# A change to a kernel

A Trainium2 kernel in raw Bass. Each change is traced through the code before it is run; then its result is given, and at the end why.

## The inputs

The reference program's inputs, by name, type and shape:

~~~text
x: float32 [16, 100, 512]
ctx_2048: float32 [16, 361, 512]
mask_BxS2_bk0: bool [16, 361]
g_xattn: float32 [1]
g_ffn: float32 [1]
L0_xattn_norm_w: float32 [512]
L0_xattn_wq: float32 [512, 512]
L0_xattn_wk: float32 [512, 512]
L0_xattn_wv: float32 [512, 512]
L0_xattn_wo: float32 [512, 512]
L0_xattn_wg: float32 [512, 512]
L0_ffn_gate_up_packed: int32 [2816, 64]
L0_ffn_gate_up_scales: float16 [4, 2816]
L0_ffn_down_packed: int32 [512, 176]
L0_ffn_down_scales: float16 [11, 512]
~~~

## The kernel

This version passes the check below. Parts that the changes do not touch are left out, as marked.

~~~python
from contextlib import ExitStack
import numpy as np
import concourse.bass as bass
from concourse import mybir
F32, F32R, BF16, F16 = mybir.dt.float32, mybir.dt.float32r, mybir.dt.bfloat16, mybir.dt.float16
I32, I16, U8 = mybir.dt.int32, mybir.dt.int16, mybir.dt.uint8
ALU = mybir.AluOpType
ACT = mybir.ActivationFunctionType
AXIS_X = mybir.AxisListType.X
B, L, D = 16, 100, 512
M = 361
HEADS, HD = 16, 32
KT = D // 128
NB = 4
GROUPS = B // NB
GT = NB * L
HG = 4
HPG = HEADS // HG
TAIL = 96
KC = NB * TAIL
CHUNK = 128
CHUNKS = KC // CHUNK
STEPS = HEADS
SEGMENTS = (((0, 96, 0), (96, 32, 1)), ((0, 64, 0), (64, 64, 1)), ((0, 32, 0), (32, 32, 1), (64, 64, 1)))
VW = HD + 2
HALF = D // 2
VALUES_SET = 2 + sum(len(rows) for rows in SEGMENTS)
FF = 1408
FT = FF // 128
TOKENS = B * L
TG = 320
FGROUPS = TOKENS // TG
ROWS = (128, 128, 64)
OTILES = tuple(min(128, TOKENS - n) for n in range(0, TOKENS, 128))
RING = 2 * TG
TILES_BESIDE = [[n for n, rows in enumerate(OTILES) if TG * (j - 1) < 128 * n + rows <= TG * j] for j in range(FGROUPS + 1)]
FP4_UNIT = 16384.0
MASKED = 1e30
KINDS = "uduudu"
PIECES = len(KINDS) * (GROUPS - 1)
UP_PIECES, DOWN_PIECES = KINDS.count("u") * (GROUPS - 1), KINDS.count("d") * (GROUPS - 1)
LEFT = [sum(1 if k == "u" else 2 for k in KINDS[:q]) for q in range(len(KINDS) + 1)]
LN_EPS, RMS_EPS = 1e-5, 1e-6
def build(nc, x, ctx_tail, ctx_full, mask, mask_tail, g_xattn, g_ffn, norm_w, wq, wk, wv, wo, wg,
          packed, gu_scales, dn_scales, identity, shifts, x1_dram, gu_dram, dn_dram, out):
    es = ExitStack()
    with es:
        def sem(name):
            return es.enter_context(nc.semaphore(name))
        def sb(stack, name, shape, dt):
            return stack.enter_context(nc.sbuf_tensor(name, shape, dt))
# ... lines 52 to 65 left out
        rstd = sb(es, "rstd", [128, 4], F32)
        phase_a, phase_b, setup_a = ExitStack(), ExitStack(), ExitStack()
        W, raw = {}, {}
        def weight(name):
            hi = sb(phase_a, f"{name}_hi", [128, KT, D], F32R)
            with ExitStack() as arrival:
                raw[name] = sb(arrival, f"{name}_raw", [128, KT, D], F32)
            W[name] = [hi, sb(phase_a, f"{name}_lo", [128, KT, D], F32R)]
# ... lines 74 to 98 left out
        oT = [sb(phase_a, f"oT_{half}", [128, HG, GT], F32R) for half in ("hi", "lo")]
        gate = [sb(phase_a, f"gate{b}", [L, D], F32) for b in range(NB)]
        words = [sb(phase_a, f"words{s}", [128, D], I32) for s in range(2)]
        fp4 = sb(phase_a, "fp4", [128, D], I32)
        scale = sb(phase_a, "scale", [128, 2 * D], F16)
        scale_a = sb(phase_a, "scale_a", [128, 2 * D], F16)
        left = [sb(phase_a, f"left{s}", [128, 2 * D], F32R) for s in range(2)]
        phase_a.close()
        wgu = [sb(phase_b, f"wgu{t}", [128, KT, 256], F32R) for t in range(FT)]
        wdn = [[sb(phase_b, f"wdn{c}_{half}", [128, D], F32R) for half in ("hi", "lo")] for c in range(FT)]
        xb = sb(phase_b, "xb", [128, 3, D], F32)
        mT = [[sb(phase_b, f"mT{s}_{half}", [128, KT, TG], F32R) for half in ("hi", "lo")] for s in range(2)]
        part = [[[sb(phase_b, f"part{s}_{i}{h}", [128, TG], F32) for h in range(2)] for i in ("gate", "up")] for s in range(2)]
        tgate = [sb(phase_b, f"tgate{s}", [128, TG], F32) for s in range(2)]
        hidden = [sb(phase_b, f"hidden{s}", [128, TG], F32) for s in range(2)]
        hT = [sb(phase_b, f"hT_{half}", [128, FT, RING], F32R) for half in ("hi", "lo")]
        yo = [sb(phase_b, f"yo{s}", [128, D], F32) for s in range(2)]
        mn = [sb(phase_b, f"mn{m}", [128, D], F32) for m in range(3)]
        xr = [sb(phase_b, f"xr{s}", [128, D], F32) for s in range(2)]
        ssq = sb(phase_b, "ssq", [128, 2], F32)
        ms = sb(phase_b, "ms", [128, 2], F32)
        rrms = sb(phase_b, "rrms", [128, 2], F32)
        coef_y = sb(phase_b, "coef_y", [128, 2], F32)
        phase_b.close()
        bank = [es.enter_context(nc.psum_tensor(f"bank{i}", [128, 512], F32)) for i in range(8)]
        PJ, SC, PT, PV = bank[0:2], bank[2:6], bank[6], bank[7]
        FLAGS = bank[7]
        s_ident = sem("identity_loaded")
        s_shift, s_scales = sem("shifts_loaded"), sem("gate_up_scales_loaded")
        s_mask = sem("mask_loaded")
        s_normw = sem("norm_w_loaded")
# ... lines 130 to 161 left out
        s_pa = sem("full_path_done")
        s_stored = sem("x1_all_stored")
        s_words, s_dscale = [sem(f"words_loaded{s}") for s in range(2)], sem("down_scales_loaded")
        s_scale, s_scaleb, s_shifted = sem("scale_cut"), sem("scale_last_bit"), sem("codes_shifted")
        s_dec, s_left, s_kept = sem("piece_decoded"), sem("piece_left"), [sem(f"piece_kept{s}") for s in range(2)]
        s_unit = sem("gate_up_scales_cast")
        s_wgu, s_wdn = [sem(f"gate_up_weight{t}") for t in range(FT)], sem("down_weights")
        s_xb = sem("x1_loaded")
        s_xr = [sem(f"x1_residual_loaded{s}") for s in range(2)]
        s_bln, s_bpow, s_mn = sem("ffn_ln_chain"), sem("ffn_rstd"), sem("mn_ready")
        s_mt, s_mthi, s_mtlo = sem("mT_ready"), sem("mT_hi"), sem("mT_lo")
        s_gu, s_ea, s_ed = sem("gate_up_ready"), sem("group_scaled_act"), sem("group_scaled_dve")
        s_gate_sum, s_up_sum = sem("gate_summed"), sem("up_summed")
        s_tg, s_sg, s_h, s_hhi, s_hlo = (sem(n) for n in ("tanh_gate", "silu_gate", "hidden_ready", "hidden_hi", "hidden_lo"))
        s_dn, s_sq, s_ms, s_rr, s_cy, s_yo = (sem(n) for n in ("down_chunk", "y_squared", "mean_square", "rrms_ready", "coef_ready", "out_ready"))
        s_out = [sem(f"out_stored{s}") for s in range(2)]
        block = es.enter_context(nc.Block())
        HI, LO = 0, 1
        def wait_apart(engine, semaphore, value):
            engine.wait_ge(semaphore, value)
            engine.sem_inc(s_apart, 1)
        ROUND, TURNED = (2, 3, 4, 5, 0), bank[1]
        TURN_AT = (5, 6, 7)
        def product_bank(j, t, i, k):
            return bank[ROUND[(2 * KT * (FT * j + t) + KT * i + k) % len(ROUND)]]
        def ring(first, count):
            return slice(first % RING, first % RING + count)
        def chunks_beside(j, t):
            chunks = [(n, c) for n in TILES_BESIDE[j] for c in range(FT)]
            per = len(TILES_BESIDE[j])
            return chunks[per * t:per * t + per]
        def tiles_done(j, t):
            if t == 0:
                j, t = j - 1, FT
            return [n for n, c in chunks_beside(j, t - 1) if c == FT - 1] if j > 0 else []
        def phase_barrier(engine):
            engine.sem_inc(s_pa, 1)
            engine.wait_ge(s_pa, 5)
        PASSES = ((HI, HI), (HI, LO), (LO, HI))
        def product(out_ap, lhs, rhs, tiles):
            last = None
            for t in range(tiles):
                for p, (a, b) in enumerate(PASSES):
                    last = nc.tensor.matmul(out_ap, lhs(a, t), rhs(b, t), start=t == 0 and p == 0,
                                            stop=t == tiles - 1 and p == 2)
            return last
        CYCLE = ["X0", "X1", "X2", "X3", "Q0", "K0", "T2", "A0", "A1", "A2", "Q1", "B0", "K1", "T3", "B1", "O0", "O1", "B2",
                 "Q2", "O2", "O3", "K2", "T0", "G0", "Q3", "K3", "G1", "T1", "G2", "G3"]
        OF_LAST = ("T2", "T3", "O0", "O1", "O2", "O3")
        SPLIT_JOBS = [n for n in CYCLE if n[0] in "XQKABT"]
        HEAD = ["X0", "X1", "X2", "X3", "Q0", "K0", "A0"]
        BESIDE = {0: ["Q1", "B0"], 1: ["K1", "T3", "B1"], 2: ["O0"], 3: ["O1", "B2"], 4: ["Q2", "O2"], 5: ["O3", "K2", "T0"],
                  6: ["G0"], 7: ["Q3"], 8: ["K3", "G1"], 9: ["T1", "G2"], 10: ["G3"], 11: ["X0", "X1"], 12: ["X2", "X3", "Q0"],
                  13: ["K0", "T2"], 14: ["A0"], 15: ["A1", "A2"]}
        LOOP_FROM, NEXT_FROM = 6, 11
        NORM_AT = {6: 0, 7: 1, 8: 2, 9: 3}
        CTX_AT = {9: (0, 1), 10: (2,), 11: (3,)}
        MASK_AT = 11
        AHEAD = 2
        SCORES_AT = 2
        PIECE_AT = {8 + q: q for q in range(len(KINDS))}
        STATS_AT, TURNED_AT = 12, {13: 0, 14: 1, 15: 2}
        FIRST_CYCLE = [n for n in CYCLE if n not in OF_LAST]
        LAST_CYCLE = [n for n in CYCLE if n in OF_LAST]
        SPLIT_OF_LAST = sum(n[0] == "T" for n in OF_LAST)
        def order(c):
            return {0: FIRST_CYCLE, GROUPS: LAST_CYCLE}.get(c, CYCLE) if isinstance(c, int) else CYCLE
        def job_bank(c, name):
            return PJ[order(c).index(name) % 2]
        def split_count(c, name):
            if isinstance(c, int) and c in (0, GROUPS):
                before = len(SPLIT_JOBS) * c - SPLIT_OF_LAST if c else 0
                return before + [n for n in order(c) if n in SPLIT_JOBS].index(name) + 1
            return len(SPLIT_JOBS) * c - SPLIT_OF_LAST + SPLIT_JOBS.index(name) + 1
        def exists(c, name):
            return not isinstance(c, int) or (1 <= c if name in OF_LAST else 0 <= c < GROUPS)
        def before_in_bank(c, name):
            at = order(c).index(name) - 2
            while at < 0:
                c = c - 1
                if isinstance(c, int) and c < 0:
                    return None
                at += len(order(c))
            return c, order(c)[at]
        def beside(g, i):
            jobs = [(g + 1 if i >= NEXT_FROM or n in OF_LAST and i > LOOP_FROM else g, n) for n in BESIDE[i]]
            return [job for job in jobs if exists(*job)]
        def step_ahead(g, i):
            g, i = (g, i + AHEAD) if i + AHEAD < STEPS else (g + 1, i + AHEAD - STEPS)
            return [(g, i)] if not isinstance(g, int) or g < GROUPS else []
        def scores_at(g, i):
            if i % HPG != SCORES_AT:
                return []
            g, hg = (g, i // HPG + 1) if i // HPG + 1 < HG else (g + 1, 0)
            return [(g, hg)] if not isinstance(g, int) or g < GROUPS else []
        def last_step(g, i):
            return (g, i - 1) if i else (g - 1, STEPS - 1)
        def value_cols(name, vh, rows, blk):
            c, half = int(name[1]), "AB".index(name[0])
            cols = slice(HPG * 2 * VW * half, HPG * 2 * VW * (half + 1))
            return vb[vh][rows, c, blk, cols].rearrange("p (h w) -> p h w", w=VW)[:, :, 0:HD]
        def wants_full(engine):
            engine.wait_ge(s_setup, SETUP)
            return engine.value_load(headkeep[0:1, 0:1], min_val=0, max_val=1)
        FULL_JOBS = [f"V{c}" for c in range(CHUNKS)] + ["X"] + [f"{k}{hg}" for hg in range(HG) for k in "KQT"]
        def full_count(b, name):
            return len(FULL_JOBS) * b + FULL_JOBS.index(name) + 1
        SETUP = 8
        FJ, FO = bank[0], bank[1]
        @block.sync
        def _(sp):
# ... lines 273 to 277 left out
            def load_weight(name, w):
                sp.dma_start(raw[name][:, :, :], w.rearrange("(k p) n -> p k n", p=128)).then_inc(s_w[name], 16)
            def load_tail_mask(g):
                sp.dma_start(mraw[:, :], mask_tail[bass.ds(g, 1), :].broadcast_to([128, KC])).then_inc(s_mraw, 16)
# ... lines 282 to 292 left out
            def load_residual(g, b):
                sp.dma_start(xa[:, b % 2, :], x[bass.ds(NB * g + b, 1)].rearrange("o t d -> (o t) d")).then_inc(s_xa[b % 2], 16)
            def load_next(g):
                for b in range(NB):
                    sp.wait_ge(s_pj, split_count(g, f"X{b}"))
                    sp.dma_start(xn[:, b, :], x[bass.ds(NB * (g + 1) + b, 1)].rearrange("o t d -> (o t) d")).then_inc(s_x[b], 16)
                wait_apart(sp, s_ctxlo, KT * (g + 1))
                sp.dma_start(ctx_raw[:, :, :], ctx_tail[bass.ds(g + 1, 1)].rearrange("o p k c -> (o p) k c")).then_inc(s_ctx, 16)
                wait_apart(sp, s_mb, g + 1)
                load_tail_mask(g + 1)
            def outputs(g, last):
                for b in range(NB):
                    sp.wait_ge(s_x1, NB * g + b + 1)
                    sp.dma_start(x1_dram[bass.ds(NB * g + b, 1)].rearrange("o t d -> (o t) d"), gate[b][:, :])\
                      .then_inc(s_x1st[b], 16)
                    if b + 2 < NB:
                        load_residual(g, b + 2)
                    elif not last:
                        load_residual(g + 1, b - 2)
            def load_piece(g, q):
                sp.dma_start(words[q % 2][:, :], packed[bass.ds(len(KINDS) * g + q, 1), :, :].broadcast_to([4, 32, D]))\
                  .then_inc(s_words[q % 2], 16)
            def load_scales(g, q):
                d = KINDS[:q].count("d")
                sp.dma_start(scale[:, :], dn_scales[bass.ds(KINDS.count("d") * g + d, 1), :].broadcast_to([128, 2 * D]))\
                  .then_inc(s_dscale, 16)
            def keep_piece(g, q):
                for r in range(LEFT[q + 1] - LEFT[q]):
                    sp.wait_ge(s_left, LEFT[-1] * g + LEFT[q] + r + 1)
                    if KINDS[q] == "u":
                        to = gu_dram[bass.ds(KINDS.count("u") * g + KINDS[:q].count("u"), 1), :, :]
                    else:
                        to = dn_dram[bass.ds(2 * (KINDS.count("d") * g + KINDS[:q].count("d")) + r, 1), :, :]
                    s = (LEFT[q] + r) % 2
                    sp.dma_start(to.rearrange("o p c -> (o p) c"), left[s][:, :].bitcast(F32)).then_inc(s_kept[s], 16)
            def next_piece(g, q):
                if q + 2 < len(KINDS):
                    sp.wait_ge(s_dec, len(KINDS) * g + q + 1)
                    load_piece(g, q + 2)
                keep_piece(g, q)
                if KINDS[q] == "d" and "d" in KINDS[q + 1:]:
                    load_scales(g, KINDS.index("d", q + 1))
            def pieces_before(g):
                load_piece(g, 0)
                load_piece(g, 1)
                load_scales(g, KINDS.index("d"))
            def load_gate_up(tiles):
                for t in tiles:
                    sp.dma_start(wgu[t][:, :, :].rearrange("p k c -> p (k c)").bitcast(F32), gu_dram[t]).then_inc(s_wgu[t], 16)
            def load_down():
                for c in range(FT):
                    for half in range(2):
                        sp.dma_start(wdn[c][half][:, :].bitcast(F32), dn_dram[2 * (c // 2) + half, :, D * (c % 2):D * (c % 2) + D]).then_inc(s_wdn, 16)
            def all_kept():
                for s in range(2):
                    sp.wait_ge(s_kept[s], 16 * (1 + LEFT[-1] // 2 * (GROUPS - 1)))
            x1_flat = x1_dram.rearrange("b t d -> (b t) d")
            out_flat = out.rearrange("b t d -> (b t) d")
            def load_x1(j):
                sp.dma_start(xb[:, 0:2, :], x1_flat[bass.ds(TG * j, 256), :].rearrange("(m p) d -> p m d", p=128)).then_inc(s_xb, 16)
                sp.dma_start(xb[0:64, 2, :], x1_flat[bass.ds(TG * j + 256, 64), :]).then_inc(s_xb, 16)
            def full_loads(b):
                sp.dma_start(ctx_raw[:, :, 0:M], ctx_full[bass.ds(b, 1)].rearrange("o k p c -> p (o k) c")).then_inc(f_load, 16)
                sp.dma_start(xa[:, 0, :], x[bass.ds(b, 1)].rearrange("o t d -> (o t) d")).then_inc(f_load, 16)
                sp.dma_start(mraw[:, 0:M], mask[bass.ds(b, 1), :].broadcast_to([128, M])).then_inc(f_load, 16)
            def full_store(b):
                sp.wait_ge(f_x1, b + 1)
                sp.dma_start(x1_dram[bass.ds(b, 1)].rearrange("o t d -> (o t) d"), xa[:, 0, :]).then_inc(f_st, 16)
                sp.wait_ge(f_st, 16 * (b + 1))
# ... lines 362 to 415 left out
            def load_residual_tile(n):
                if n >= 2:
                    sp.wait_ge(s_yo, n - 1)
                sp.dma_start(xr[n % 2][0:OTILES[n], :], x1_flat[128 * n:128 * n + OTILES[n], :]).then_inc(s_xr[n % 2], 16)
            def store_tile(n):
                sp.wait_ge(s_yo, n + 1)
                sp.dma_start(out_flat[128 * n:128 * n + OTILES[n], :], yo[n % 2][0:OTILES[n], :]).then_inc(s_out[n % 2], 16)
            def next_x1(j):
                sp.wait_ge(s_mn, 3 * j)
                load_x1(j)
# ... lines 426 to 439 left out
        def _(pool):
            nc.gpsimd.memset(halfpow[:, :], -0.5).then_inc(s_pconst, 1)
            nc.gpsimd.memset(ones[:, :], 1.0).then_inc(s_pconst, 1)
            def mask_bias(g):
                wait_apart(pool, s_mraw, 16 * (g + 1))
                if not isinstance(g, int) or g:
                    wait_apart(pool, s_sc, STEPS * g)
                nc.gpsimd.tensor_scalar(mb[:, :], mraw[:, :], 1.0, MASKED, ALU.subtract, ALU.mult).then_inc(s_mb, 1)
            def ctx_lo(g, k):
                pool.wait_ge(s_ctxhi, KT * g + k + 1)
                nc.gpsimd.tensor_tensor(ctxT[LO][:, k, :], ctx_raw[:, k, :], ctxT[HI][:, k, :].bitcast(F32),
                                        ALU.subtract).then_inc(s_ctxlo, 1)
            def layer_pow(g, b):
                pool.wait_ge(s_ln, 3 * (NB * g + b) + 3)
                nc.gpsimd.tensor_tensor(rstd[0:L, b:b + 1], var[0:L, b:b + 1], halfpow[0:L, b:b + 1], ALU.pow)\
                  .then_inc(s_pow, 1)
            def step(g, i, last=False):
                if last and i == STATS_AT:
                    ffn_rstd(0)
                if not last and i in NORM_AT:
                    layer_pow(g + 1, NORM_AT[i])
                if not last:
                    for k in CTX_AT.get(i, ()):
                        ctx_lo(g + 1, k)
                    if i == MASK_AT:
                        mask_bias(g + 1)
            def weight_lo(name, k):
                pool.wait_ge(s_whole[name], k + 1)
                nc.gpsimd.tensor_tensor(W[name][LO][:, k, :], raw[name][:, k, :], W[name][HI][:, k, :].bitcast(F32), ALU.subtract)\
                  .then_inc(s_split[name], 1)
            nc.gpsimd.memset(vb[HI][:, :, :, :].bitcast(F32), 0.0).then_inc(s_vones, 1)
            pool.wait_ge(s_pconst, 2)
            for b in range(NB):
                layer_pow(0, b)
            nc.gpsimd.memset(vb[LO][:, :, :, :].bitcast(F32), 0.0).then_inc(s_vones, 1)
            for n, (c, first, count, blk) in enumerate((c, *seg) for c in range(CHUNKS) for seg in SEGMENTS[c]):
                wait_apart(pool, s_vones, n + 2)
                nc.gpsimd.memset(vb[HI][first:first + count, c, blk, :].rearrange("p (h w) -> p h w", w=VW)[:, :, HD:HD + 1].bitcast(F32),
                                 1.0).then_inc(s_vones, 1)
            wait_apart(pool, s_vones, VALUES_SET)
            for k in range(KT):
                ctx_lo(0, k)
# ... lines 482 to 485 left out
            def ffn_rstd(j):
                pool.wait_ge(s_bln, 3 * j + 3)
                nc.gpsimd.tensor_tensor(rstd[:, 0:3], var[:, 0:3], halfpow[:, 0:3], ALU.pow).then_inc(s_bpow, 1)
            with pool.If(wants_full(pool)):
                with pool.Fori(0, B) as b:
                    pool.wait_ge(f_ln, 3 * b + 3)
                    nc.gpsimd.tensor_tensor(rstd[0:L, 0:1], var[0:L, 0:1], halfpow[0:L, 0:1], ALU.pow).then_inc(f_pow, 1)
                pool.wait_ge(f_pow, B)
                phase_barrier(pool)
                ffn_rstd(0)
            with pool.Else():
                for i in range(LOOP_FROM):
                    step(0, i)
                with pool.Fori(0, GROUPS - 1) as g:
                    for i in range(LOOP_FROM, STEPS):
                        step(g, i)
                    for i in range(LOOP_FROM):
                        step(g + 1, i)
                for i in range(LOOP_FROM, STEPS):
                    step(GROUPS - 1, i, True)
            def hidden_lo(j, t):
                n = FT * j + t
                pool.wait_ge(s_hhi, n + 1)
                cols = ring(TG * j, TG)
                nc.gpsimd.tensor_tensor(hT[LO][:, t, cols], hidden[n % 2][:, :], hT[HI][:, t, cols].bitcast(F32), ALU.subtract)\
                  .then_inc(s_hlo, 1)
            def gate_sum(j, t):
                n = FT * j + t
                a, b = part[n % 2][0]
                pool.wait_ge(s_ed, 4 * n + 2)
                nc.gpsimd.tensor_tensor(a[:, :], a[:, :], b[:, :], ALU.add).then_inc(s_gate_sum, 1)
            def up_sum(j, t):
                n = FT * j + t
                a, b = part[n % 2][1]
                pool.wait_ge(s_ed, 4 * n + 4)
                nc.gpsimd.tensor_tensor(a[:, :], a[:, :], b[:, :], ALU.add).then_inc(s_up_sum, 1)
            def rms_tile(n):
                slot, rows = n % 2, OTILES[n]
                pool.wait_ge(s_ms, n + 1)
                nc.gpsimd.tensor_tensor(rrms[0:rows, slot:slot + 1], ms[0:rows, slot:slot + 1], halfpow[0:rows, 0:1], ALU.pow)\
                  .then_inc(s_rr, 1)
            for j in range(FGROUPS):
                for t in range(FT):
                    for n in tiles_done(j, t):
                        rms_tile(n)
                    gate_sum(j, t)
                    if t == 2 and j + 1 < FGROUPS:
                        ffn_rstd(j + 1)
                    if t:
                        hidden_lo(j, t - 1)
                    elif j:
                        hidden_lo(j - 1, FT - 1)
                    up_sum(j, t)
            for n in tiles_done(FGROUPS, 0):
                rms_tile(n)
            hidden_lo(FGROUPS - 1, FT - 1)
            for n in TILES_BESIDE[FGROUPS]:
                rms_tile(n)
        @block.scalar
        def _(act):
            def weight_hi(name, k):
                if k == 0:
                    act.wait_ge(s_w[name], 16)
                src = raw[name][:, k, :]
                if name in ("wq", "wg"):
                    nc.scalar.activation(W[name][HI][:, k, :], src, ACT.Copy, scale=normw[:, k:k + 1]).then_inc(s_whole[name], 1)
                else:
                    nc.scalar.activation(W[name][HI][:, k, :], src, ACT.Copy).then_inc(s_whole[name], 1)
            def ctx_hi(g, k):
                if k == 0:
                    act.wait_ge(s_ctx, 16 * (g + 1))
                    if not isinstance(g, int) or g:
                        act.wait_ge(s_pj, split_count(g - 1, "K3"))
                nc.scalar.activation(ctxT[HI][:, k, :], ctx_raw[:, k, :], ACT.Copy).then_inc(s_ctxhi, 1)
            def job_hi(c, name):
                n = int(name[1])
                src = job_bank(c, name)
                if name[0] == "G":
                    act.wait_ge(s_g, NB * c + n + 1)
                    if not isinstance(c, int) or c:
                        act.wait_ge(s_x1st[n], 16 * c + 16)
                    nc.scalar.activation(gate[n][:, :], src[0:L, :], ACT.Tanh, scale=0.5).then_inc(s_gate, 1)
                    return
                act.wait_ge(s_pj, split_count(c, name))
# ... lines 570 to 579 left out
                elif name[0] == "K":
                    last = nc.scalar.activation(kT[HI][:, :], src[:, 0:KC], ACT.Copy)
                else:
                    last = nc.scalar.activation(oT[HI][:, n, :], src[:, 0:GT], ACT.Copy)
                last.then_inc(s_pjhi, 1)
            def exp_step(g, i):
                n = STEPS * g + i
                act.wait_ge(s_max, n + 1)
                if not isinstance(n, int) or n >= 2:
                    act.wait_ge(s_pt, n - 1)
                for b in range(NB):
                    cols = slice(TAIL * b, TAIL * b + TAIL)
                    last = nc.scalar.activation(probs[i % 2][:, cols], SC[i % HPG][0:L, cols], ACT.Exp, bias=nmax[:, i % 4, b:b + 1])
                last.then_inc(s_exp, 1)
            def probsT_hi(g, i):
                n = STEPS * g + i
                act.wait_ge(s_pt, n + 1)
                if not isinstance(n, int) or n >= 2:
                    act.wait_ge(s_pv, n - 1)
                nc.scalar.activation(pT[i % 2][HI][:, :, :].rearrange("k c t -> k (c t)"), PT[:, 0:CHUNKS * L],
                                     ACT.Copy).then_inc(s_pthi, 1)
            def step(g, i, last=False):
                probsT_hi(g, i)
                for ahead in step_ahead(g, i):
                    exp_step(*ahead)
                for job in beside(g, i):
                    if job[1][0] != "O":
                        job_hi(*job)
                if last and i in TURNED_AT:
                    mT_hi(0, TURNED_AT[i])
                if not last:
                    for k in CTX_AT.get(i, ()):
                        ctx_hi(g + 1, k)
# ... lines 613 to 633 left out
            def mT_hi(j, m):
                act.wait_ge(s_mt, 3 * j + m + 1)
                rows = ROWS[m]
                nc.scalar.activation(mT[j % 2][HI][:, :, 128 * m:128 * m + rows],
                                     TURNED[:, 0:KT * rows].rearrange("p (k t) -> p k t", k=KT), ACT.Copy).then_inc(s_mthi, 1)
# ... lines 639 to 653 left out
            with act.If(wants_full(act)):
# ... lines 655 to 657 left out
                with act.Fori(0, B) as b:
# ... lines 659 to 675 left out
                    act.wait_ge(f_g, b + 1)
                    nc.scalar.activation(gate[0][:, :], FJ[0:L, :], ACT.Tanh, scale=0.5).then_inc(f_gate, 1)
                act.wait_ge(f_gate, B)
                phase_barrier(act)
                for m in range(3):
                    mT_hi(0, m)
            with act.Else():
# ... lines 683 to 697 left out
                job_hi(GROUPS, "T3")
            def scale_product(j, t, i, k):
                n = FT * j + t
                if n >= 2:
                    act.wait_ge(s_h, n - 1)
                act.wait_ge(s_gu, 2 * KT * n + KT * i + k + 1)
                nc.scalar.activation(part[n % 2][i][k][:, :], product_bank(j, t, i, k)[:, 0:TG], ACT.Copy,
                                     scale=scale32[:, t, i, k:k + 1]).then_inc(s_ea, 1)
            def tanh_gate(j, t):
                n = FT * j + t
                act.wait_ge(s_gate_sum, n + 1)
                nc.scalar.activation(tgate[n % 2][:, :], part[n % 2][0][0][:, :], ACT.Tanh, scale=0.5).then_inc(s_tg, 1)
            def hidden_hi(j, t):
                n = FT * j + t
                act.wait_ge(s_h, n + 1)
                if j >= 2:
                    act.wait_ge(s_dn, FT * (-(-TG * (j - 1) // 128) - 1) + t + 1)
                nc.scalar.activation(hT[HI][:, t, ring(TG * j, TG)], hidden[n % 2][:, :], ACT.Copy).then_inc(s_hhi, 1)
            def square(n):
                slot, rows = n % 2, OTILES[n]
                if n >= 2:
                    act.wait_ge(s_out[slot], 16 * (n // 2))
                act.wait_ge(s_dn, FT * (n + 1))
                nc.scalar.activation(yo[slot][0:rows, :], bank[6 + slot][0:rows, :], ACT.Square,
                                     accum_out=ssq[0:rows, slot:slot + 1]).then_inc(s_sq, 1)
            act.wait_ge(s_unit, 1)
            act.wait_ge(s_stored, 1)
            for j in range(FGROUPS):
                for t in range(FT):
                    for n in tiles_done(j, t):
                        square(n)
                    for k in range(2):
                        scale_product(j, t, 0, k)
                    scale_product(j, t, 1, 0)
                    if t:
                        hidden_hi(j, t - 1)
                    elif j:
                        hidden_hi(j - 1, FT - 1)
                    scale_product(j, t, 1, 1)
                    if t in TURN_AT and j + 1 < FGROUPS:
                        mT_hi(j + 1, TURN_AT.index(t))
                    tanh_gate(j, t)
            for n in tiles_done(FGROUPS, 0):
                square(n)
            hidden_hi(FGROUPS - 1, FT - 1)
            for n in TILES_BESIDE[FGROUPS]:
                square(n)
        @block.vector
        def _(dve):
            nc.vector.memset(mv[:, :, :], 0.0).then_inc(s_setup, 1)
            def weight_lo(name, k):
                dve.wait_ge(s_whole[name], k + 1)
                lo, hi = W[name][LO][:, k, :], W[name][HI][:, k, :].bitcast(F32)
                if name in ("wq", "wg"):
                    last = nc.vector.scalar_tensor_tensor(lo, raw[name][:, k, :], normw[:, k:k + 1], hi, ALU.mult, ALU.subtract)
                else:
                    last = nc.vector.tensor_tensor(lo, raw[name][:, k, :], hi, ALU.subtract)
                last.then_inc(s_split[name], 1)
            def job_lo(c, name):
# ... lines 757 to 770 left out
                elif name[0] == "K":
                    last = nc.vector.tensor_tensor(kT[LO][:, :], src[:, 0:KC], kT[HI][:, :].bitcast(F32), ALU.subtract)
                else:
                    last = nc.vector.tensor_tensor(oT[LO][:, n, :], src[:, 0:GT], oT[HI][:, n, :].bitcast(F32), ALU.subtract)
                last.then_inc(s_pjlo, 1)
            def layer_stats(g, b):
                c = 3 * (NB * g + b)
                dve.wait_ge(s_x[b], 16 * (g + 1))
                nc.vector.bn_stats(stats[0:L, b, :], xn[:, b, :]).then_inc(s_ln, 1)
                wait_apart(dve, s_ln, c + 1)
                nc.vector.bn_aggr(mv[0:L, b, :], stats[0:L, b, :]).then_inc(s_ln, 1)
                dve.wait_ge(s_ln, c + 2)
                nc.vector.tensor_scalar(var[0:L, b:b + 1], mv[0:L, b, 1:2], 1.0 + RMS_EPS, LN_EPS * RMS_EPS, ALU.mult, ALU.add)\
                  .then_inc(s_ln, 1)
            def normalise(g, b):
                dve.wait_ge(s_pow, NB * g + b + 1)
                nc.vector.tensor_scalar(xn[:, b, :], xn[:, b, :], mv[0:L, b, 0:1], rstd[0:L, b:b + 1], ALU.subtract, ALU.mult)\
                  .then_inc(s_xn, 1)
            def row_max(g, i):
                dve.wait_ge(s_sc, STEPS * g + i + 1)
                nc.vector.tensor_reduce(nmax[:, i % 4, :], SC[i % HPG][0:L, 0:KC].rearrange("t (b k) -> t b k", b=NB),
                                        AXIS_X, ALU.max, negate=True).then_inc(s_max, 1)
            def probsT_lo(g, i):
                dve.wait_ge(s_pthi, STEPS * g + i + 1)
                nc.vector.tensor_tensor(pT[i % 2][LO][:, :, :].rearrange("k c t -> k (c t)"), PT[:, 0:CHUNKS * L],
                                        pT[i % 2][HI][:, :, :].rearrange("k c t -> k (c t)").bitcast(F32), ALU.subtract)\
                  .then_inc(s_ptlo, 1)
            def attn_norm(g, i):
                n, hg, h = STEPS * g + i, i // HPG, i % HPG
                pv = PV[0:L, 0:NB * VW].rearrange("t (b w) -> t b w", w=VW)
                dve.wait_ge(s_pv, n + 1)
                nc.vector.reciprocal(rinv[:, i % 4, :].unsqueeze(2), pv[:, :, HD:HD + 1]).then_inc(s_inv, 1)
                dve.wait_ge(s_inv, n + 1)
                nc.vector.tensor_tensor(o[hg % 2][:, :, HD * h:HD * h + HD], pv[:, :, 0:HD],
                                        rinv[:, i % 4, :].unsqueeze(2).broadcast_to([L, NB, HD]), ALU.mult).then_inc(s_on, 1)
            def output(g, b):
                n = NB * g + b
                dve.wait_ge(s_gate, n + 1)
                dve.wait_ge(s_o, n + 1)
                nc.vector.scalar_tensor_tensor(gate[b][:, :], gate[b][:, :], 1.0, job_bank(g + 1, f"O{b}")[0:L, :],
                                               ALU.add, ALU.mult).then_inc(s_gated, 1)
                dve.wait_ge(s_gated, n + 1)
                dve.wait_ge(s_xa[b % 2], 32 * g + 16 * (b // 2 + 1))
                nc.vector.scalar_tensor_tensor(gate[b][:, :], gate[b][:, :], coef_a[0:L, bass.ds(n, 1)], xa[:, b % 2, :],
                                               ALU.mult, ALU.add).then_inc(s_x1, 1)
            def step(g, i, last=False):
                def dequant(stage):
                    if not last and i in PIECE_AT:
                        decode(g, PIECE_AT[i], stage)
# ... lines 820 to 876 left out
            SIGN, MAGNITUDE = 0x80008000 - (1 << 32), 0x0E000E00
# ... lines 878 to 911 left out
            def scales_cast():
                dve.wait_ge(s_shift, 16)
                dve.wait_ge(s_scales, 16)
                nc.vector.tensor_scalar(scale32[:, :, :, :].rearrange("p t i k -> p (t i k)"), scale16[:, :], FP4_UNIT, None,
                                        ALU.mult).then_inc(s_unit, 1)
            def ffn_stats(j, m):
                rows = ROWS[m]
                if m == 0:
                    dve.wait_ge(s_xb, 32 * (j + 1))
                last = nc.vector.bn_stats(stats[0:rows, m, :], xb[0:rows, m, :])
                if m < 2:
                    return
                last.then_inc(s_bln, 1)
                wait_apart(dve, s_bln, 3 * j + 1)
                for mm, rows in enumerate(ROWS):
                    last = nc.vector.bn_aggr(mv[0:rows, mm, :], stats[0:rows, mm, :])
                last.then_inc(s_bln, 1)
                dve.wait_ge(s_bln, 3 * j + 2)
                nc.vector.tensor_scalar(var[:, 0:3], mv[:, 0:3, 1], LN_EPS, None, ALU.add).then_inc(s_bln, 1)
            def ffn_normalise(j, m):
                rows = ROWS[m]
                if m == 0:
                    dve.wait_ge(s_bpow, j + 1)
                for g in range(KT):
                    cols = slice(128 * g, 128 * g + 128)
                    last = nc.vector.tensor_scalar(mn[m][0:rows, cols].rearrange("t (e p) -> t p e", e=4),
                                                   xb[0:rows, m, cols].rearrange("t (p e) -> t p e", e=4), mv[0:rows, m, 0:1],
                                                   rstd[0:rows, m:m + 1], ALU.subtract, ALU.mult)
                last.then_inc(s_mn, 1)
            def mT_lo(j, m):
                rows = ROWS[m]
                dve.wait_ge(s_mthi, 3 * j + m + 1)
                nc.vector.tensor_tensor(mT[j % 2][LO][:, :, 128 * m:128 * m + rows],
                                        TURNED[:, 0:KT * rows].rearrange("p (k t) -> p k t", k=KT),
                                        mT[j % 2][HI][:, :, 128 * m:128 * m + rows].bitcast(F32), ALU.subtract).then_inc(s_mtlo, 1)
# ... lines 947 to 963 left out
            with dve.If(wants_full(dve)):
# ... lines 965 to 974 left out
                with dve.Fori(0, B) as b:
# ... lines 976 to 1011 left out
                    dve.wait_ge(f_o, b + 1)
                    nc.vector.scalar_tensor_tensor(gate[1][:, :], gate[0][:, :], 1.0, FO[0:L, :], ALU.add, ALU.mult)\
                      .then_inc(f_gated, 1)
                    dve.wait_ge(f_gated, b + 1)
                    nc.vector.scalar_tensor_tensor(xa[:, 0, :], gate[1][:, :], coef_a[0:L, bass.ds(b, 1)], xa[:, 0, :],
                                                   ALU.mult, ALU.add).then_inc(f_x1, 1)
                scales_cast()
                with dve.Fori(0, GROUPS - 1) as g:
# ... lines 1020 to 1040 left out
                    for i in range(LOOP_FROM, STEPS):
                        step(g, i)
                    for i in range(LOOP_FROM):
                        step(g + 1, i)
                for i in range(LOOP_FROM, STEPS):
                    step(GROUPS - 1, i, True)
                attn_norm(GROUPS - 1, STEPS - 1)
                job_lo(GROUPS, "T3")
                for b in range(NB):
                    output(GROUPS - 1, b)
            def scale_add(j, t, i, k):
                n = FT * j + t
                onto = part[n % 2][i][k - 2][:, :]
                dve.wait_ge(s_gu, 2 * KT * n + KT * i + k + 1)
                dve.wait_ge(s_ea, 4 * n + 2 * i + k - 1)
                nc.vector.scalar_tensor_tensor(onto, product_bank(j, t, i, k)[:, 0:TG], scale32[:, t, i, k:k + 1], onto,
                                               ALU.mult, ALU.add).then_inc(s_ed, 1)
            def gated(j, t):
                n = FT * j + t
                dve.wait_ge(s_tg, n + 1)
                if n >= 2:
                    dve.wait_ge(s_hlo, n - 1)
                nc.vector.scalar_tensor_tensor(hidden[n % 2][:, :], tgate[n % 2][:, :], 1.0, part[n % 2][0][0][:, :], ALU.add, ALU.mult)\
                  .then_inc(s_sg, 1)
            def times_up(j, t):
                n = FT * j + t
                dve.wait_ge(s_sg, n + 1)
                dve.wait_ge(s_up_sum, n + 1)
                nc.vector.tensor_tensor(hidden[n % 2][:, :], hidden[n % 2][:, :], part[n % 2][1][0][:, :], ALU.mult).then_inc(s_h, 1)
            def mean_square(n):
                slot, rows = n % 2, OTILES[n]
                dve.wait_ge(s_sq, n + 1)
                nc.vector.tensor_scalar(ms[0:rows, slot:slot + 1], ssq[0:rows, slot:slot + 1], 1.0 / D, RMS_EPS * (2 / FP4_UNIT) ** 2,
                                        ALU.mult, ALU.add).then_inc(s_ms, 1)
            def output_tile(n):
                slot, rows = n % 2, OTILES[n]
                dve.wait_ge(s_rr, n + 1)
                nc.vector.tensor_scalar(coef_y[0:rows, slot:slot + 1], rrms[0:rows, slot:slot + 1], tanhs[0:rows, 1:2], None,
                                        ALU.mult).then_inc(s_cy, 1)
                dve.wait_ge(s_cy, n + 1)
                dve.wait_ge(s_xr[slot], 16 * (n // 2 + 1))
                nc.vector.scalar_tensor_tensor(yo[slot][0:rows, :], bank[6 + slot][0:rows, :], coef_y[0:rows, slot:slot + 1],
                                               xr[slot][0:rows, :], ALU.mult, ALU.add).then_inc(s_yo, 1)
            for j in range(FGROUPS):
                for t in range(FT):
                    for n in tiles_done(j, t):
                        mean_square(n)
                    for k in (2, 3):
                        scale_add(j, t, 0, k)
                    if t:
                        times_up(j, t - 1)
                    elif j:
                        times_up(j - 1, FT - 1)
                    if j + 1 < FGROUPS:
                        if t < 3:
                            ffn_stats(j + 1, t)
                        elif t < 6:
                            ffn_normalise(j + 1, t - 3)
                    for k in (2, 3):
                        scale_add(j, t, 1, k)
                    gated(j, t)
                    for n in tiles_done(j, t):
                        output_tile(n)
                    if t in TURN_AT and j + 1 < FGROUPS:
                        mT_lo(j + 1, TURN_AT.index(t))
            for n in tiles_done(FGROUPS, 0):
                mean_square(n)
            times_up(FGROUPS - 1, FT - 1)
            for n in tiles_done(FGROUPS, 0):
                output_tile(n)
            for n in TILES_BESIDE[FGROUPS]:
# ... lines 1112 to 1114 left out
        def _(pe):
            def open_bank(c, name):
                before = before_in_bank(c, name)
                if before is None:
                    return
                c, other = before
                if other[0] == "G":
                    pe.wait_ge(s_gate, NB * c + int(other[1]) + 1)
                elif other[0] == "O":
                    pe.wait_ge(s_gated, NB * (c - 1) + int(other[1]) + 1)
                else:
                    pe.wait_ge(s_pjlo, split_count(c, other))
            def job(c, name):
# ... lines 1128 to 1148 left out
                elif name[0] == "T":
                    owner = c - 1 if name in OF_LAST else c
                    pe.wait_ge(s_on, STEPS * owner + HPG * n + HPG)
                    for b in range(NB):
# ... lines 1153 to 1182 left out
            def transpose_probs(g, i):
                n = STEPS * g + i
                pe.wait_ge(s_exp, n + 1)
                if not isinstance(n, int) or n:
                    pe.wait_ge(s_ptlo, n)
                for c in range(CHUNKS):
                    last = nc.tensor.transpose(PT[:, L * c:L * c + L], probs[i % 2][:, CHUNK * c:CHUNK * c + CHUNK], ident[0:L, 0:L])
                last.then_inc(s_pt, 1)
            def attend(g, i):
                n = STEPS * g + i
                pe.wait_ge(s_ptlo, n + 1)
                if i in (0, STEPS // 2):
                    pe.wait_ge(s_pjlo, split_count(g, "B2" if i else "A2"))
                if not isinstance(n, int) or n:
                    pe.wait_ge(s_on, n)
                for c in (0, 2, 1):
                    for p, (ph, vh) in enumerate(PASSES):
                        last = nc.tensor.matmul(PV[0:L, VW * c:VW * c + 2 * VW].rearrange("t (b w) -> t b w", w=VW), pT[i % 2][ph][:, c, :],
                                                vb[vh][:, c, :, VW * i:VW * i + VW], start=c == 0 and p == 0, stop=c == 1 and p == 2)
                last.then_inc(s_pv, 1)
# ... lines 1203 to 1229 left out
            def transpose_tile(j, m):
                rows = ROWS[m]
                wait_apart(pe, s_mn, 3 * j + m + 1)
                if j or m:
                    pe.wait_ge(s_mtlo, 3 * j + m)
                for k in range(KT):
                    last = nc.tensor.transpose(TURNED[:, rows * k:rows * k + rows],
                                               mn[m][0:rows, 128 * k:128 * k + 128], ident[0:rows, 0:rows])
                last.then_inc(s_mt, 1)
            def open_bank_of(n, p):
                n, p = (n, p - len(ROUND)) if p >= len(ROUND) else (n - 1, p - len(ROUND) + 2 * KT)
                if n < 0:
                    return
                if p % KT < 2:
                    pe.wait_ge(s_ea, 4 * n + 2 * (p // KT) + p % KT + 1)
                else:
                    pe.wait_ge(s_ed, 4 * n + 2 * (p // KT) + p % KT - 1)
            def full_job(b, name):
                n = int(name[1:] or 0)
                if name == FULL_JOBS[0]:
                    pe.wait_ge(f_ctx, b + 3 + CHUNKS)
                else:
                    pe.wait_ge(f_pjlo, full_count(b, name) - 1)
                if name[0] == "V":
                    last = product(FJ[:, :], lambda a, k: ctxT[a][:, k, CHUNK * n:CHUNK * n + CHUNK],
                                   lambda a, k: W["wv"][a][:, k, :], KT)
                elif name[0] == "X":
                    pe.wait_ge(f_xn, b + 1)
                    for k in range(KT):
                        last = nc.tensor.transpose(FJ[:, L * k:L * k + L], xn[:, 0, 128 * k:128 * k + 128], ident[0:L, 0:L])
                elif name[0] == "Q":
                    last = product(FJ[:, 0:L], lambda a, k: W["wq"][a][:, k, 128 * n:128 * n + 128],
                                   lambda a, k: xT[a][:, k, 0:L], KT)
                elif name[0] == "K":
                    last = product(FJ[:, 0:KC], lambda a, k: W["wk"][a][:, k, 128 * n:128 * n + 128],
                                   lambda a, k: ctxT[a][:, k, :], KT)
                else:
                    pe.wait_ge(f_on, HEADS * b + HPG * n + HPG)
                    last = nc.tensor.transpose(FJ[:, 0:L], o[0][:, 0, :], ident[0:L, 0:L])
                last.then_inc(f_pj, 1)
# ... lines 1270 to 1341 left out
            def down(n, c):
                rows, slot = OTILES[n], n % 2
                cols = ring(128 * n, rows)
                if c == 0 and n >= 2:
                    pe.wait_ge(s_yo, n - 1)
                if n == 0 and c == 0:
                    pe.wait_ge(s_wdn, 16 * 2 * FT)
                pe.wait_ge(s_hlo, FT * ((128 * n + rows - 1) // TG) + c + 1)
                for p, (a, b) in enumerate(PASSES):
                    last = nc.tensor.matmul(bank[6 + slot][0:rows, :], hT[a][:, c, cols], wdn[c][b][:, :],
                                            start=c == 0 and p == 0, stop=c == FT - 1 and p == 2)
                last.then_inc(s_dn, 1)
# ... lines 1354 to 1368 left out
INPUTS = ("x", "ctx_tail", "ctx_full", "mask", "mask_tail", "g_xattn", "g_ffn", "norm_w", "wq", "wk", "wv", "wo", "wg",
          "packed", "gu_scales", "dn_scales", "identity", "shifts")
def hidden_order(a, axis):
    a = np.moveaxis(a, axis, 0)
    a = a.reshape(FT, 32, 4, *a.shape[1:])
    a = a.swapaxes(1, 2).reshape(FF, *a.shape[3:])
    return np.moveaxis(a, 0, axis)
# ... lines 1376 to 1383 left out
    def interleave(w):
        both = [hidden_order(w[:, i * FF:(i + 1) * FF], 1).reshape(w.shape[0], FT, 1, 128) for i in range(2)]
        return np.concatenate(both, 2).reshape(w.shape[0], 2 * FF)
# ... lines 1387 to 1403 left out
def kernel(**inputs):
# ... lines 1405 to 1409 left out
    for name in INPUTS:
        a = np.ascontiguousarray(laid[name])
        arrays[f"in_{name}"] = a
        args.append(nc.dram_tensor(f"in_{name}", a.shape, mybir.dt.from_np(a.dtype), kind="ExternalInput").ap())
    args.append(nc.dram_tensor("x1_scratch", (B, L, D), F32, kind="Internal").ap())
    args.append(nc.dram_tensor("gate_up_scratch", (UP_PIECES, 128, 2 * D), F32, kind="Internal").ap())
    args.append(nc.dram_tensor("down_scratch", (2 * DOWN_PIECES, 128, 2 * D), F32, kind="Internal").ap())
    args.append(nc.dram_tensor("out_x", (B, L, D), F32, kind="ExternalOutput").ap())
# ... lines 1418 to 1421 left out
~~~

## The check

Each version is built for the chip and then run in the instruction-level simulator with its race detector on. The run must end, and the outputs must be finite and agree with the reference within bounds. A version can fail by a data race, a semaphore race, a deadlock, NaN or inf, wrong values, a read of memory that it has not written, or a refusal by the build. The simulator fills memory that was never written with NaN and refuses most reads of bytes that still belong to an earlier tile. The race detector takes semaphore waits and drains, with what follows from them, as order. Queue order serves between TensorE's matmuls and transposes, except in the row-tile case below; on another engine it does not order a compute instruction's write after an earlier compute instruction's read, whatever the distance. It also counts as data races, when nothing orders them, two engines on one PSUM bank and 32-partition quadrant, reads included; two matmuls from different row tiles of one tiling mode into one bank and quadrant; and two Pool instructions in which different Q7 cores both read or both write the same 16 partitions, the cores being counted from each operand's start partition. A wait on an engine's compute instruction covers its earlier compute instructions. Most reads of SBUF or PSUM bytes last written under another tensor's name are refused, padding included.

## Change 1, to the kernel above

~~~diff
--- before.py
+++ after.py
@@ -108,13 +108,13 @@
         wdn = [[sb(phase_b, f"wdn{c}_{half}", [128, D], F32R) for half in ("hi", "lo")] for c in range(FT)]
         xb = sb(phase_b, "xb", [128, 3, D], F32)
         mT = [[sb(phase_b, f"mT{s}_{half}", [128, KT, TG], F32R) for half in ("hi", "lo")] for s in range(2)]
-        part = [[[sb(phase_b, f"part{s}_{i}{h}", [128, TG], F32) for h in range(2)] for i in ("gate", "up")] for s in range(2)]
+        part = [[[sb(phase_b, f"part{s}_{i}{h}", [128, TG], F32) for h in range(n)] for i, n in (("gate", 2), ("up", 1))] for s in range(2)]
         tgate = [sb(phase_b, f"tgate{s}", [128, TG], F32) for s in range(2)]
         hidden = [sb(phase_b, f"hidden{s}", [128, TG], F32) for s in range(2)]
         hT = [sb(phase_b, f"hT_{half}", [128, FT, RING], F32R) for half in ("hi", "lo")]
         yo = [sb(phase_b, f"yo{s}", [128, D], F32) for s in range(2)]
+        xr = [sb(phase_b, f"xr{s}", [128, D], F32) for s in range(2)]
         mn = [sb(phase_b, f"mn{m}", [128, D], F32) for m in range(3)]
-        xr = [sb(phase_b, f"xr{s}", [128, D], F32) for s in range(2)]
         ssq = sb(phase_b, "ssq", [128, 2], F32)
         ms = sb(phase_b, "ms", [128, 2], F32)
         rrms = sb(phase_b, "rrms", [128, 2], F32)
@@ -171,7 +171,7 @@
         s_bln, s_bpow, s_mn = sem("ffn_ln_chain"), sem("ffn_rstd"), sem("mn_ready")
         s_mt, s_mthi, s_mtlo = sem("mT_ready"), sem("mT_hi"), sem("mT_lo")
         s_gu, s_ea, s_ed = sem("gate_up_ready"), sem("group_scaled_act"), sem("group_scaled_dve")
-        s_gate_sum, s_up_sum = sem("gate_summed"), sem("up_summed")
+        s_gate_sum = sem("gate_summed")
         s_tg, s_sg, s_h, s_hhi, s_hlo = (sem(n) for n in ("tanh_gate", "silu_gate", "hidden_ready", "hidden_hi", "hidden_lo"))
         s_dn, s_sq, s_ms, s_rr, s_cy, s_yo = (sem(n) for n in ("down_chunk", "y_squared", "mean_square", "rrms_ready", "coef_ready", "out_ready"))
         s_out = [sem(f"out_stored{s}") for s in range(2)]
@@ -512,13 +512,8 @@
             def gate_sum(j, t):
                 n = FT * j + t
                 a, b = part[n % 2][0]
-                pool.wait_ge(s_ed, 4 * n + 2)
+                pool.wait_ge(s_ed, 5 * n + 2)
                 nc.gpsimd.tensor_tensor(a[:, :], a[:, :], b[:, :], ALU.add).then_inc(s_gate_sum, 1)
-            def up_sum(j, t):
-                n = FT * j + t
-                a, b = part[n % 2][1]
-                pool.wait_ge(s_ed, 4 * n + 4)
-                nc.gpsimd.tensor_tensor(a[:, :], a[:, :], b[:, :], ALU.add).then_inc(s_up_sum, 1)
             def rms_tile(n):
                 slot, rows = n % 2, OTILES[n]
                 pool.wait_ge(s_ms, n + 1)
@@ -535,7 +530,6 @@
                         hidden_lo(j, t - 1)
                     elif j:
                         hidden_lo(j - 1, FT - 1)
-                    up_sum(j, t)
             for n in tiles_done(FGROUPS, 0):
                 rms_tile(n)
             hidden_lo(FGROUPS - 1, FT - 1)
@@ -733,7 +727,6 @@
                         hidden_hi(j, t - 1)
                     elif j:
                         hidden_hi(j - 1, FT - 1)
-                    scale_product(j, t, 1, 1)
                     if t in TURN_AT and j + 1 < FGROUPS:
                         mT_hi(j + 1, TURN_AT.index(t))
                     tanh_gate(j, t)
@@ -1050,9 +1043,11 @@
                     output(GROUPS - 1, b)
             def scale_add(j, t, i, k):
                 n = FT * j + t
-                onto = part[n % 2][i][k - 2][:, :]
+                onto = part[n % 2][i][k - 2 if i == 0 else 0][:, :]
                 dve.wait_ge(s_gu, 2 * KT * n + KT * i + k + 1)
-                dve.wait_ge(s_ea, 4 * n + 2 * i + k - 1)
+                dve.wait_ge(s_ea, 3 * n + (k - 1 if i == 0 else 3))
+                if i == 1 and k > 1:
+                    dve.wait_ge(s_ed, 5 * n + 1 + k)
                 nc.vector.scalar_tensor_tensor(onto, product_bank(j, t, i, k)[:, 0:TG], scale32[:, t, i, k:k + 1], onto,
                                                ALU.mult, ALU.add).then_inc(s_ed, 1)
             def gated(j, t):
@@ -1065,7 +1060,7 @@
             def times_up(j, t):
                 n = FT * j + t
                 dve.wait_ge(s_sg, n + 1)
-                dve.wait_ge(s_up_sum, n + 1)
+                dve.wait_ge(s_ed, 5 * n + 5)
                 nc.vector.tensor_tensor(hidden[n % 2][:, :], hidden[n % 2][:, :], part[n % 2][1][0][:, :], ALU.mult).then_inc(s_h, 1)
             def mean_square(n):
                 slot, rows = n % 2, OTILES[n]
@@ -1096,7 +1091,7 @@
                             ffn_stats(j + 1, t)
                         elif t < 6:
                             ffn_normalise(j + 1, t - 3)
-                    for k in (2, 3):
+                    for k in (1, 2, 3):
                         scale_add(j, t, 1, k)
                     gated(j, t)
                     for n in tiles_done(j, t):
@@ -1240,10 +1235,11 @@
                 n, p = (n, p - len(ROUND)) if p >= len(ROUND) else (n - 1, p - len(ROUND) + 2 * KT)
                 if n < 0:
                     return
-                if p % KT < 2:
-                    pe.wait_ge(s_ea, 4 * n + 2 * (p // KT) + p % KT + 1)
+                i, k = p // KT, p % KT
+                if k < 2 - i:
+                    pe.wait_ge(s_ea, 3 * n + (k + 1 if i == 0 else 3))
                 else:
-                    pe.wait_ge(s_ed, 4 * n + 2 * (p // KT) + p % KT - 1)
+                    pe.wait_ge(s_ed, 5 * n + (k - 1 if i == 0 else k + 2))
             def full_job(b, name):
                 n = int(name[1:] or 0)
                 if name == FULL_JOBS[0]:
~~~

### Trace

1. The hunks, in order.
 - Allocation: `part[s]` keeps two gate buffers and one up buffer. `xr` moves in front of `mn`. Everything after the first up buffer of slot 0 gets a new address.
 - Semaphores: `s_up_sum` is gone.
 - Pool: `gate_sum` waits 5n+2 and `up_sum` and its call are removed.
 - ACT: `scale_product(j, t, 1, 1)` is removed.
 - DVE: `scale_add` takes up k=1,2,3 onto one buffer with new waits. `times_up` waits on `s_ed`.
 - PE: `open_bank_of` gets new release counts for banks 2,3,4,5,0.

2. Counts of `s_ea`. ACT increments once for gate k=0, gate k=1 and up k=0, giving 3n+1, 3n+2 and 3n+3. For n=0 these are 1,2,3; for n=27 they are 82,83,84; for n=54 (j=4, t=10) they are 163,164,165. DVE gate k=2 waits 3n+1 and adds onto `part[..][0][0]`, which ACT's k=0 wrote. Gate k=3 waits 3n+2 and adds onto buffer 1. All up adds wait 3n+3, the write of `part[..][1][0]`.

3. Counts of `s_ed`. DVE does gate 2,3 and then up 1,2,3: 5n+1 to 5n+5. `gate_sum` waits 5n+2, the completion of gate k=3. Up k=2 waits 5n+1+2 = 5n+3, set by up k=1. Up k=3 waits 5n+4, set by k=2. `times_up` waits 5n+5. At n=54 these are 272, 273, 274 and 275, and the total is 55*5 = 275. The three chained in-place adds each have a completion wait, which matters because the Trainium skill says the DRAIN does not make a same-engine read after write safe.

4. Does a leftover index reach a missing buffer? `scale_product` is called with (i,k) = (0,0), (0,1), (1,0) only. `scale_add` uses index 0 for i=1. `gate_sum` unpacks `part[n % 2][0]`, which still has two entries. `times_up` reads `[1][0]`. No index reaches past the up list.

5. PSUM release. Product p of tile n uses `ROUND[(8n+p) % 5]`, so p=5,6,7 reuse the banks of p=0,1,2 of the same n, and p=0..4 reuse those of p=3..7 of n-1.
 - n=0: p=0..4 go to n=-1 and return. p=5 waits `s_ea` 1, p=6 `s_ea` 2, p=7 `s_ed` 1 (k-1 with k=2).
 - n=1: p=0 maps to (0,3), `s_ed` 2. p=1 maps to (0,4), i=1 and k=0: `k < 2 - i` is true, `s_ea` 3. p=2 maps to (0,5), k=1: false, `s_ed` 0+1+2=3. p=3 gives 4, p=4 gives 5.
 - n=54: p=2 maps to (53,5) and waits 268 = 5*53+3.
 Each count is the reader's own completion. Up k=1 is now read by DVE, and its release moved to `s_ed` with it. TURNED is bank 1 and the down banks are 6 and 7, outside the round. The body of the products code is left out; the verdict uses only this helper.

6. Reuse of `part` two tiles on. ACT's `scale_product` for n waits `s_h` >= n-1, which is `times_up` of n-2. That read the up buffer after 5(n-2)+5 and followed `gated` through `s_sg`; `gated` followed `s_tg`, and tanh followed `s_gate_sum`. So both gate buffers, the up buffer and `tgate` are free. At n=2 the wait is `s_h` >= 1, set by tile 0. DVE touches the buffer only after ACT's `s_ea` of tile n. No pair is left open.

7. Waits that left with `up_sum`. `times_up(n)` used to cover Pool's `gate_sum(n)` and `hidden_lo(n-1)`. Is either now uncovered? `gate_sum(n)` reaches DVE through `s_tg` and `s_sg`. `gated(n)` waits `s_hlo` >= n-1 before it rewrites `hidden[n % 2]`, so `hidden_lo(n-2)` is done. `var`, `rstd`, `ms` and `rrms` have `s_bpow`, `s_bln`, `s_rr` and `s_ms`. Pool's neighbours `gate_sum`, `ffn_rstd` and `hidden_lo` use different buffers and start at partition 0, so each core meets only its own partitions.

8. Waits that left with `scale_product(1, 1)`. DVE's former wait at 4n+4 and PE's release of p=5 covered ACT's `hidden_hi(n-1)`. PE reads `hT` behind `s_hlo`, and `hidden_lo` waits `s_hhi`, so both halves are covered. Rewriting the ring is guarded by `s_dn` in `hidden_hi`, which Pool inherits. DVE's `gated(n)` follows tanh(n), which stands after `hidden_hi(n-1)`.

9. Can the new order lock? ACT at tile n: three products, `hidden_hi(n-1)` on `s_h` n, a possible `mT_hi`, tanh on `gate_sum(n)`. DVE: gate 2 and 3, `times_up(n-1)` on earlier `s_sg` and its own 5(n-1)+5, LN work, up 1 to 3 on `s_ea` 3n+3, then `gated(n)`. ACT reaches 3n+3 before it waits on `times_up(n-1)`, and DVE reaches that without tile n's tanh. At t=5, `mT_hi` needs a PE transpose, whose `s_mn` comes at t=3..5 ahead of the up adds. The up adds do not wait on anything ACT does after up k=0. PE's p=2 of n+1 waits on up k=1 of n, which needs PE's finished products and ACT's up k=0 of n. Pool's `ffn_rstd(j+1)` at t=2 follows `s_bln` from DVE's t=2, before `ffn_normalise` at t=3. No cycle.

10. Addresses. Two 1280-byte buffers go: 2560 bytes per partition less, so space cannot run out from this. Relative to phase B's base, wgu 45056 + wdn 45056 + xb 6144 + mT 20480 = 116736, unchanged. Part was 10240 and is 7680; tgate, hidden (2560 each) and hT (56320) put `yo` at 185856 instead of 188416. `mn` was at 192512 and is at 189952 + 4096 = 194048, ending at 200192. `xr` goes from 198656 to 189952.

11. `mn` matters because its first group is filled while the last attention group still runs (STATS_AT 12, TURNED_AT 13 to 15). It moves up 1536 bytes. Phase A ends with gate, words, fp4, scale, scale_a, left. Moving up moves away from `gate`, which is live until the last outputs, toward decode buffers, which are idle in the last group (`not last and i in PIECE_AT`). Could a DMA out of `left` still read them? `all_kept` waits for both `s_kept`; its place in the sync queue is left out. `mn` is written behind `s_bpow`, `s_bln` and `s_xb`, a DMA on that same sync queue.

12. `xr`, 8704 bytes lower, may land on `gate`. `load_residual_tile(0)` and `(1)` have no wait of their own, and their call site is left out. If it follows the wait on the x1 stores, it is ordered. `yo`, `part`, `hT` and `tgate` are written in phase B only behind ACT's `act.wait_ge(s_stored, 1)` and what follows from it. No printed line puts an `xr` load ahead of the stores, and placing `xr` low while keeping `mn` high fits a late load.

13. Operands: the new up k=1 add is one PSUM tensor, one SBUF tensor and a `[128,1]` SBUF scalar, as for k=2,3. One PSUM tensor input is within the Trainium skill's limit for VectorE. The sum holds the same four scaled products in another order, an fp32 rounding difference only.

14. Weighing: counts, bank releases and reuse all close. The riskiest new access is the in-place chain on `part[n % 2][1][0]`, closed by `dve.wait_ge(s_ed, 5 * n + 1 + k)` and, for the reader, `dve.wait_ge(s_ed, 5 * n + 5)`. The remaining doubt is the move of `xr` against unseen issue points, which would be a data race. The forecast is a pass.

Verdict before the run: it passes the check (chance of passing: 85 in 100).

### Result

The version passed the check. It also gave the right result on a Trainium2 chip.

## Why change 1 passed

A near version read memory that it had not written, or went out of bounds:

~~~text
RuntimeError: Attempt to read data for sbuf tensor gate2 (id: 69) accessed memory that's potentially conflicting with
  - mn0 (line 51, 
~~~

From that version to this one:

~~~diff
--- before.py
+++ after.py
@@ -114,6 +114,6 @@
         hT = [sb(phase_b, f"hT_{half}", [128, FT, RING], F32R) for half in ("hi", "lo")]
         yo = [sb(phase_b, f"yo{s}", [128, D], F32) for s in range(2)]
+        xr = [sb(phase_b, f"xr{s}", [128, D], F32) for s in range(2)]
         mn = [sb(phase_b, f"mn{m}", [128, D], F32) for m in range(3)]
-        xr = [sb(phase_b, f"xr{s}", [128, D], F32) for s in range(2)]
         ssq = sb(phase_b, "ssq", [128, 2], F32)
         ms = sb(phase_b, "ms", [128, 2], F32)
~~~

The easiest place to break is the address of `mn`, which `ffn_normalise` fills. By `STATS_AT` and `TURNED_AT` that falls in the last attention group, while `gate` is still live. Shrinking `part` from 10240 to 7680 bytes lowers everything after it by 2560. With `mn` still in front of `xr`, as in the near version, `mn0` starts at 189952 from phase B's base instead of 192512. The message shows the effect: a read of `gate2` meets bytes conflicting with `mn0`. The reader is likely `output` or the store `gate[b][:, :]`; the message names no instruction.

In this version `xr` stands first and takes 189952 to 194048. `mn0` starts at 194048, 1536 bytes above the place that passed before, so it stays off `gate`. `xr` now lies on those low bytes. The pass shows that its loads come late enough; their call site is left out.

The rule is the checker's ban on reading bytes last written under another tensor's name; the layout comes from the code.

The counts hold too: `s_ea` gives three per tile, `s_ed` five. The in-place up adds are chained by `dve.wait_ge(s_ed, 5 * n + 1 + k)`. The Trainium skill says that DRAIN alone does not protect such a read after write.

The trace in hindsight. The forecast was right. Steps 10 and 11 decided it: `mn` "moves up 1536 bytes", away from `gate`, and 194048 - 192512 = 1536 recounts. The totals 165 for `s_ea` and 275 for `s_ed` and the release count 268 also recount.

Step 14 put the in-place chain first, but the near version's run shows the placement of `mn` as the fault that was nearest. Step 12 rested on the unseen call site of `load_residual_tile`, and step 11 partly on the unseen place of `all_kept`. The result settles both doubts for this version. Step 5 used only the printed helper, without the products code.

To carry over. When a buffer is removed from a phase whose memory overlays an earlier one, recompute the start of each later buffer. Compare those written before the earlier phase ends with that phase's live tensors.
